# A change to a kernel

A Trainium2 kernel in Tile for eight cores. Each change is traced through the code before it is run; then its result is given, and at the end why.

## The inputs

From the reference program:

~~~python
kernel_name = 'mk_adaln_ffn_d1_seqx_r4_2280d0'
~~~

The reference program's inputs, by name, type and shape, before any split over the cores:

~~~text
x: bfloat16 [64, 64, 512]
cond_2048: bfloat16 [64, 512]
L0_cond_coupling: bfloat16 [512, 512]
L0_cond_bias: bfloat16 [512]
L0_ffn_gate_w: bfloat16 [8, 512]
L0_ffn_gate_bias: bfloat16 [8]
L0_ffn_shared_gw: bfloat16 [1408, 512]
L0_ffn_shared_dw: bfloat16 [512, 704]
L0_ffn_up_w: bfloat16 [8, 704, 512]
L0_ffn_down_w: bfloat16 [8, 512, 352]
~~~

## The kernel

This version passes the check below.

~~~python
import numpy as np
import concourse.bass as bass
from concourse import mybir
from concourse.masks import make_identity
F32 = mybir.dt.float32
BF = mybir.dt.bfloat16
U32 = mybir.dt.uint32
AF = mybir.ActivationFunctionType
OP = mybir.AluOpType
ET = mybir.EngineType
H, EPS, ALPHA, BETA, CL = 0.01, 0.08, 0.7, 0.8, 20.0
SHIFT = ALPHA / BETA
T = 64
GROUPS = [16, 16, 16, 12, 4]
ALL = [list(range(8))]
CS = [H / 2, H / 2, H, H / 6]
def linear_forms():
    e = np.eye(6)
    d, p, q, q2, q3, q4 = e
    a1, a2 = H / 2 * EPS, H * EPS
    p2 = p + a1 * (q - BETA * p)
    p3 = p + a1 * (q2 - BETA * p2)
    p4 = p + a2 * (q3 - BETA * p3)
    g1 = H / 2 * (d - p)
    d2 = q + H / 2 * (d - p2)
    d3 = q + H * (d - p3)
    en = (q2 + 2 * q3 - q) / 3 + H / 6 * (d - p4)
    pn = (p2 + 2 * p3 + p4 - p) / 3 + a2 / 6 * (q4 - BETA * p4)
    return np.stack([g1, d2, d3, en, pn])
LF = linear_forms()
U0 = LF[1, 1] / LF[1, 2]
UI = [U0, LF[0, 1], LF[1, 1], LF[2, 1]]
UO = UI[1:] + UI[:1]
KU = [-CS[s] / 3 * UI[s] ** 3 / UO[s] for s in range(4)]
KV = [k * UI[s] / UO[s] for s, k in enumerate([CS[0] + 1.0, CS[1], CS[2], CS[3] + 1.0 / 3])]
QCL = CL / abs(U0)
TB = [(0, 4), (4, 12), (12, 28), (28, 44), (44, 64)]
def input_shard_spec():
    c = ("core_a", "core_b", "hbm")
    return {"x": (c, None, None), "cond_2048": (c, None)}
class Tasks:
    def __init__(self):
        self.q = {"pe": [], "act": [], "dve": [], "pool": []}
        self.now = 0
    def add(self, eng, cost, fn, deps=(), after=()):
        t = {"cost": cost, "fn": fn, "deps": list(deps), "after": list(after), "at": None}
        self.q[eng].append(t)
        return t
    def ready(self, t):
        return all(d["at"] is not None and d["at"] < self.now for d in t["deps"]) and all(d["at"] is not None for d in t["after"])
    def run(self, eng, budget):
        Q = self.q[eng]
        i = 0
        while i < min(len(Q), 12):
            if Q[i]["cost"] <= budget and self.ready(Q[i]):
                t = Q.pop(i)
                t["fn"]()
                t["at"] = self.now
                budget -= t["cost"]
                i = 0
            else:
                i += 1
    def flush(self):
        while any(self.q.values()):
            self.now += 1
            for e in ("pe", "act", "dve", "pool"):
                self.run(e, 2000)
def kernel(tc, ins, outs):
    nc = tc.nc
    V, S, G, PE = nc.vector, nc.scalar, nc.gpsimd, nc.tensor
    x, cond, out = ins["x"], ins["cond_2048"], outs[0]
    with tc.sbuf_pool(name="const", bufs=1) as cp, tc.sbuf_pool(name="wk", bufs=3) as wk, \
         tc.sbuf_pool(name="fw", bufs=4) as fw, tc.sbuf_pool(name="grp", bufs=2) as gp, \
         tc.psum_pool(name="ps", bufs=1) as pp, tc.psum_pool(name="gu", bufs=3) as pgu, \
         tc.psum_pool(name="acc", bufs=1) as pacc, tc.psum_pool(name="misc", bufs=1) as pm:
        warm = cp.tile([128, 1], F32, name="warm")
        V.memset(warm[:], 0.0)
        S.activation(warm[:], warm[:], AF.Tanh)
        cb = cp.tile([8, 512], BF, name="cb")
        nc.gpsimd.dma_start(out=cb[:], in_=cond[:, :])
        bb = cp.tile([4, 128], BF, name="bb")
        nc.gpsimd.dma_start(out=bb[:], in_=ins["L0_cond_bias"].rearrange("(a b) -> a b", b=128))
        CT = cp.tile([128, 4, 512], BF, name="CT")
        nc.sync.dma_start_transpose(out=CT[:], in_=ins["L0_cond_coupling"][:, :])
        XT = cp.tile([128, 4, 512], BF, name="XT")
        nc.sync.dma_start_transpose(out=XT[:], in_=x[:, :, :].rearrange("b t n -> (b t) n"))
        gwb = cp.tile([8, 512], BF, name="gwb")
        nc.gpsimd.dma_start(out=gwb[:], in_=ins["L0_ffn_gate_w"][:, :])
        gbias = cp.tile([128, 8], BF, name="gbias")
        nc.gpsimd.dma_start(out=gbias[:], in_=ins["L0_ffn_gate_bias"].rearrange("(o e) -> o e", o=1).to_broadcast([128, 8]))
        SGT = cp.tile([128, 4, 1408], BF, name="SGT")
        nc.sync.dma_start_transpose(out=SGT[:], in_=ins["L0_ffn_shared_gw"][:, :])
        SDT = cp.tile([128, 6, 512], BF, name="SDT")
        for j in range(5):
            nc.sync.dma_start_transpose(out=SDT[:, j:j + 1, :], in_=ins["L0_ffn_shared_dw"][:, j * 128:j * 128 + 128])
        UPT = [cp.tile([128, 4, 704], BF, name=f"UPT{e}") for e in range(8)]
        DNT = [cp.tile([128, 3, 512], BF, name=f"DNT{e}") for e in range(8)]
        for e in range(8):
            nc.sync.dma_start_transpose(out=UPT[e][:], in_=ins["L0_ffn_up_w"][e, :, :])
            for j in range(2):
                nc.sync.dma_start_transpose(out=DNT[e][:, j:j + 1, :], in_=ins["L0_ffn_down_w"][e, :, j * 128:j * 128 + 128])
        identf = cp.tile([128, 128], F32, name="identf")
        make_identity(nc, identf[:])
        rag = cp.tile([128, 8, 4, 96], BF, name="rag")
        for e in range(8):
            nc.gpsimd.dma_start(out=rag[:, e, :, :], in_=ins["L0_ffn_down_w"][e, :, 256:352].rearrange("(a p) h -> p a h", p=128))
        rags = cp.tile([128, 4, 64], BF, name="rags")
        nc.gpsimd.dma_start(out=rags[:], in_=ins["L0_ffn_shared_dw"][:, 640:704].rearrange("(a p) h -> p a h", p=128))
        Q3 = [cp.tile([128, 4, 8, 4], F32, name=f"Q3_{i}") for i in range(6)]
        for t_ in Q3:
            V.memset(t_[:, :, :, 0], 0.0)
        DL = [cp.tile([128, 4, 32, 4], F32, name=f"DL{i}") for i in range(2)]
        for t_ in DL:
            for s in range(4):
                for c, v in enumerate((KU[s], 0.0, KV[s])):
                    V.memset(t_[:, s, :, c], float(v))
        cbf = cp.tile([8, 512], F32, name="cbf")
        V.tensor_copy(cbf[:], cb[:])
        bbf = cp.tile([4, 128], F32, name="bbf")
        V.tensor_copy(bbf[:], bb[:])
        mps = pm.tile([128, 512], F32, name="mps")
        for k in range(4):
            PE.transpose(mps[:, k * 8:k * 8 + 8], cbf[:, k * 128:(k + 1) * 128], identf[:8, :8])
        PE.transpose(mps[:, 32:36], bbf[:, :], identf[:4, :4])
        qraw0 = cp.tile([128, 4, 8], F32, name="qraw0")
        V.tensor_scalar(qraw0[:], mps[:, 0:32].rearrange("p (a b) -> p a b", a=4), float(1 / U0), 0.0, OP.mult, OP.add)
        for c in range(3):
            V.tensor_copy(Q3[0][:, :, :, c + 1], qraw0[:])
        p0 = cp.tile([128, 32], F32, name="p0")
        V.tensor_scalar(p0[:], mps[:, 0:32], -SHIFT, None, OP.add)
        RD = [float(LF[s, 0] / LF[s, 1]) for s in range(4)]
        bs = cp.tile([128, 4, 4], F32, name="bs")
        for s in range(4):
            V.tensor_scalar(bs[:, s, :], mps[:, 32:36], -SHIFT, RD[s], OP.add, OP.mult)
        DDt = [cp.tile([128, hi - lo, 4, 32], F32, name=f"DD{lo}") for lo, hi in TB]
        def dd_op(eng, blk, s, k):
            lo, hi = TB[blk]
            dst = DDt[blk][:, :, s, k * 8:k * 8 + 8].rearrange("p t b -> p b t")
            src = XT[:, k, :].rearrange("p (b t) -> p b t", t=T)[:, :, lo:hi]
            if eng is V:
                V.tensor_scalar(dst, src, RD[s], bs[:, s, k:k + 1], OP.mult, OP.add)
            else:
                S.activation(dst, src, AF.Identity, bias=bs[:, s, k:k + 1], scale=RD[s])
        for s in range(4):
            for k in range(4):
                dd_op(V, 0, s, k)
        identb = cp.tile([128, 128], BF, name="identb")
        V.tensor_copy(identb[:], identf[:])
        gwf = cp.tile([8, 512], F32, name="gwf")
        V.tensor_copy(gwf[:], gwb[:])
        gbf = cp.tile([128, 8], F32, name="gbf")
        V.tensor_copy(gbf[:], gbias[:])
        for k in range(4):
            PE.transpose(mps[:, 64 + k * 8:72 + k * 8], gwf[:, k * 128:(k + 1) * 128], identf[:8, :8])
        GWT = cp.tile([128, 4, 8], F32, name="GWT")
        V.tensor_copy(GWT[:], mps[:, 64:96].rearrange("p (a b) -> p a b", a=4))
        iota8i = cp.tile([128, 8], mybir.dt.int32, name="iota8i")
        G.iota(iota8i[:], pattern=[[1, 8]], base=0, channel_multiplier=0)
        iota8 = cp.tile([128, 8], F32, name="iota8")
        V.tensor_copy(iota8[:], iota8i[:])
        every_out = out[:, :, :].rearrange("(r b) t n -> t b r n", b=8)
        TK = Tasks()
        def weight_tasks():
            for e in range(9):
                psr = {}
                w = 96 if e < 8 else 64
                def tr(e=e, psr=psr, w=w):
                    psr["t"] = pm.tile([128, 512], BF, name="mps")
                    for a in range(4):
                        src = rag[:, e, a, :] if e < 8 else rags[:, a, :]
                        PE.transpose(psr["t"][:w, a * 128:(a + 1) * 128], src, identb[:])
                def ev(lo, e=e, psr=psr, w=w):
                    dst = DNT[e][:w, 2, lo:lo + 256] if e < 8 else SDT[:w, 5, lo:lo + 256]
                    S.activation(dst, psr["t"][:w, lo:lo + 256], AF.Copy)
                a_ = TK.add("pe", 250, tr, [prev_ev] if e else [])
                TK.add("act", 310, lambda f=ev: f(0), [a_])
                prev_ev = TK.add("act", 310, lambda f=ev: f(256), [a_])
            return prev_ev
        def ffn(t0, ts, QF):
            n = ts * 8
            L = {}
            xn = gp.tile([128, 512], BF, name="xn")
            for i in range(ts):
                nc.sync.dma_start(out=xn[i * 8:i * 8 + 8, :], in_=x[:, t0 + i, :])
            QB = gp.tile([128, 4, 128], BF, name="QB")
            for c in range(2):
                tqb = TK.add("act", 310, lambda c=c: S.activation(QB[:, 2 * c:2 * c + 2, :n], QF[:, 2 * c:2 * c + 2, :n], AF.Copy))
            def tl(nm, shape, dt=F32):
                L[nm] = gp.tile(shape, dt, name=nm)
                return L[nm]
            def gate():
                L["lg"] = pm.tile([128, 512], F32, name="mps")
                for k in range(4):
                    PE.matmul(L["lg"][:n, 0:8], QF[:, k, :n], GWT[:, k, :], start=(k == 0), stop=(k == 3))
            def gact():
                S.activation(tl("lt", [128, 8])[:n], L["lg"][:n, 0:8], AF.Tanh, scale=0.5)
                S.activation(tl("ls", [128, 8])[:n], L["lg"][:n, 0:8], AF.Silu)
                S.activation(tl("lg_", [128, 8])[:n], L["lg"][:n, 0:8], AF.Copy)
            steps = [
                ("pool", lambda: G.tensor_scalar(tl("lm", [128, 8])[:n], L["lg_"][:n], -1.0, 0.0, OP.min, OP.add)),
                ("pool", lambda: G.tensor_scalar(tl("mk", [128, 8])[:n], L["lg_"][:n], -1.0, 0.0, OP.is_lt, OP.add)),
                ("pool", lambda: G.tensor_scalar(tl("s1", [128, 8])[:n], L["lt"][:n], 0.5, 0.5, OP.mult, OP.add)),
                ("dve", lambda: V.reciprocal(tl("lr", [128, 8])[:n], L["lm"][:n])),
                ("pool", lambda: G.tensor_tensor(tl("s2", [128, 8])[:n], L["ls"][:n], L["lr"][:n], OP.mult)),
                ("pool", lambda: G.tensor_tensor(tl("s3", [128, 8])[:n], L["s2"][:n], L["s1"][:n], OP.subtract)),
                ("pool", lambda: G.tensor_tensor(tl("s4", [128, 8])[:n], L["s3"][:n], L["mk"][:n], OP.mult)),
                ("pool", lambda: G.tensor_tensor(tl("sc", [128, 8])[:n], L["s4"][:n], L["s1"][:n], OP.add)),
                ("pool", lambda: G.tensor_tensor(tl("sb", [128, 8])[:n], L["sc"][:n], gbf[:n], OP.add)),
                ("dve", lambda: V.max(tl("mx", [128, 8])[:n], L["sb"][:n])),
                ("dve", lambda: V.max_index(tl("mi", [128, 8], U32)[:n], L["mx"][:n], L["sb"][:n])),
                ("dve", lambda: V.tensor_copy(tl("mif", [128, 2])[:n], L["mi"][:n, 0:2])),
                ("dve", lambda: V.scalar_tensor_tensor(tl("o1", [128, 8])[:n], iota8[:n], L["mif"][:n, 0:1], L["sc"][:n], OP.is_equal, OP.mult)),
                ("dve", lambda: V.scalar_tensor_tensor(tl("o2", [128, 8])[:n], iota8[:n], L["mif"][:n, 1:2], L["sc"][:n], OP.is_equal, OP.mult)),
                ("pool", lambda: G.tensor_tensor(tl("ws", [128, 8])[:n], L["o1"][:n], L["o2"][:n], OP.add)),
                ("dve", lambda: V.reduce_sum(tl("wsum", [128, 1])[:n], L["ws"][:n], axis=mybir.AxisListType.X)),
                ("dve", lambda: V.reciprocal(tl("wr", [128, 1])[:n], L["wsum"][:n])),
                ("dve", lambda: V.tensor_scalar(tl("we", [128, 8], BF)[:n], L["ws"][:n], L["wr"][:n, 0:1], None, OP.mult)),
            ]
            tg0 = TK.add("pe", 400, gate, [tqb] + ([self_prev["misc"]] if self_prev["misc"] else []))
            tga = TK.add("act", 300, gact, [tg0])
            jobs = []
            for j in range(6):
                w = 128 if j < 5 else 64
                jobs.append((SGT, 704 + j * 128, j * 128, w, SDT[:w, j, :], None))
            for e in range(8):
                for j in range(3):
                    w = 128 if j < 2 else 96
                    jobs.append((UPT[e], j * 128, 352 + j * 128, w, DNT[e][:w, j, :], e))
            nj = len(jobs)
            st = [dict() for _ in jobs]
            dn_t = []
            def down_task(i, W, w, dn, e):
                def down():
                    if i == 0:
                        L["acc"] = pacc.tile([128, 512], F32, name="acc")
                    if i == 0:
                        PE.matmul(L["acc"][:n, :], identb[:n, :n], xn[:n, :], start=True, stop=False)
                    PE.matmul(L["acc"][:n, :], st[i]["h"][:w, :n], dn, start=False, stop=(i == nj - 1))
                deps = [st[i]["th"]]
                if i == 0 and self_prev["acc"]:
                    deps.append(self_prev["acc"])
                st[i]["td"] = TK.add("pe", 264, down, deps, [st[i - 1]["td"]] if i else [])
            rt = {}
            def routing():
                prev, peng = tga, "act"
                for eng, f in steps:
                    t_ = TK.add(eng, 75 if eng == "dve" else 150, f, [prev] if eng != peng else [], [prev] if eng == peng else [])
                    prev, peng = t_, eng
                tl("WE", [128, 8, 128], BF)
                tcp = prev
                for hf in range(2):
                    def wmm(hf=hf):
                        L["wps"] = pm.tile([128, 512], F32, name="mps")
                        for e in range(4):
                            ee = hf * 4 + e
                            PE.matmul(L["wps"][:, e * 128:e * 128 + n], L["we"][:n, ee:ee + 1].to_broadcast([n, 128]), identb[:n, :n], start=True, stop=True)
                    tm_ = TK.add("pe", 220, wmm, [tcp])
                    for e2 in range(2):
                        def wcp(hf=hf, e2=e2):
                            S.activation(L["WE"][:, hf * 4 + e2 * 2:hf * 4 + e2 * 2 + 2, :n],
                                         L["wps"][:].rearrange("p (a b) -> p a b", a=4)[:, e2 * 2:e2 * 2 + 2, :n], AF.Copy)
                        tcp = TK.add("act", 310, wcp, [tm_])
                self_prev["misc"] = tcp
                rt["tWE"] = tcp
            LAG = 3
            for i, (W, go, uo, w, dn, e) in enumerate(jobs):
                if i == 2:
                    routing()
                d0 = [tqb]
                hist = self_prev["h"]
                if len(hist) >= 3:
                    d0.append(hist[-3])
                def mmp(hf, k0, i=i, W=W, os=(go, uo), w=w):
                    if hf == 0 and k0 == 0:
                        st[i]["gu"] = pgu.tile([128, 2, 128], F32, name="gu")
                    o = os[hf]
                    for k in range(k0, k0 + 2):
                        PE.matmul(st[i]["gu"][:w, hf, :n], W[:, k, o:o + w], QB[:, k, :n], start=(k == 0), stop=(k == 3))
                t2 = None
                for hf in range(2):
                    for k0 in (0, 2):
                        t2 = TK.add("pe", 132, lambda hf=hf, k0=k0, f=mmp: f(hf, k0), d0, [t2] if t2 else ([self_prev["gu"]] if self_prev["gu"] else []))
                self_prev["gu"] = t2
                def act(i=i, w=w):
                    st[i]["sg"] = fw.tile([128, 128], BF, name="sg")
                    S.activation(st[i]["sg"][:w, :n], st[i]["gu"][:w, 0, :n], AF.Silu)
                t3 = TK.add("act", 160, act, [t2])
                def hmul(lo, hi, i=i, w=w):
                    if lo == 0:
                        st[i]["h"] = fw.tile([128, 128], BF, name="h")
                    V.tensor_tensor(st[i]["h"][:w, lo:hi], st[i]["sg"][:w, lo:hi], st[i]["gu"][:w, 1, lo:hi], OP.mult)
                hs, h2s = self_prev["hc"], self_prev["h2c"]
                t4 = TK.add("dve", 200, lambda f=hmul: f(0, n), [t3], [hs[-4]()] if len(hs) >= 4 else [])
                self_prev["h"].append(t4)
                st[i]["th"] = t4
                if e is not None:
                    def wmul(i=i, w=w, e=e):
                        h2 = fw.tile([128, 128], BF, name="h2")
                        G.tensor_tensor(h2[:w, :n], st[i]["h"][:w, :n], L["WE"][:w, e, :n], OP.mult)
                        st[i]["h"] = h2
                    st[i]["th"] = tw = TK.add("pool", 383, wmul, [t4, rt["tWE"]], [h2s[-4]()] if len(h2s) >= 4 else [])
                    h2s.append(lambda i=i: st[i]["td"])
                    hs.append(lambda tw=tw: tw)
                else:
                    hs.append(lambda i=i: st[i]["td"])
                if i >= LAG:
                    down_task(i - LAG, *[jobs[i - LAG][a] for a in (0, 3, 4, 5)])
            for i in range(nj - LAG, nj):
                down_task(i, *[jobs[i][a] for a in (0, 3, 4, 5)])
            last = st[nj - 1]["td"]
            res = tl("res", [128, 512], BF)
            for c in range(2):
                lastd = TK.add("act", 270, lambda c=c: S.activation(res[:n, c * 256:(c + 1) * 256], L["acc"][:n, c * 256:(c + 1) * 256], AF.Copy), [last])
            self_prev["acc"] = lastd
            def send():
                every = gp.tile([128, 8, 512], BF, name="every")
                with tc.collective(replica_groups=ALL, shared_outs=[every[:n]], sems=1) as cc:
                    (recv,) = cc.sems
                    inc = cc.remote_dma_broadcast_einops(every[:n], res[:n], remote_sem=recv, repeat="R p f -> S p R f")
                    cc.wait_inc(recv, inc, acquire=[every[:n]])
                for i in range(ts):
                    nc.sync.dma_start(out=every_out[t0 + i], in_=every[i * 8:i * 8 + 8, :, :])
            TK.add("pool", 300, send, [lastd])
        self_prev = {"misc": None, "acc": None, "h": [], "gu": None, "hc": [], "h2c": []}
        CH = [(0, 1), (1, 2), (2, 4)]
        with tc.manual_schedule(engines={ET.PE, ET.Activation, ET.DVE, ET.Pool}):
            ddt = {b_: [TK.add("act", 300 if b_ > 1 else 250, lambda b_=b_, s=s, k=k: dd_op(S, b_, s, k)) for s in range(4) for k in range(4)] for b_ in (1, 2)}
            self_prev["misc"] = weight_tasks()
            ddt.update({b_: [TK.add("act", 310, lambda b_=b_, s=s, k=k: dd_op(S, b_, s, k)) for s in range(4) for k in range(4)] for b_ in (3, 4)})
            def sc(nm, src, c):
                t_ = wk.tile([128, 32], F32, name=nm)
                S.activation(t_[:], src, AF.Copy, scale=float(c))
                return t_
            def add(nm, a, b):
                t_ = wk.tile([128, 32], F32, name=nm)
                G.tensor_tensor(t_[:], a, b, OP.add)
                return t_
            def vec(q3_):
                return q3_[:, :, :, 1].rearrange("p a b -> p (a b)")
            def drive(t):
                b_ = [i for i, (lo, hi) in enumerate(TB) if lo <= t < hi][0]
                return DDt[b_][:, t - TB[b_][0], :, :]
            def first_d(t, p):
                if t < T:
                    for b_, lst in ddt.items():
                        if TB[b_][0] == t:
                            for k_ in lst:
                                if k_["at"] is None:
                                    TK.q["act"].remove(k_)
                                    k_["fn"]()
                                    k_["at"] = TK.now
                    G.tensor_tensor(DL[t % 2][:, 0, :, 3], p[:], drive(t)[:, 0, :], OP.add)
            q3 = Q3[0]
            qi = 1
            p = p0
            thsrc = qraw0
            t0 = 0
            first_d(0, p0)
            for ts in GROUPS:
                QF = gp.tile([128, 4, 128], F32, name="QF", bufs=3)
                for t in range(t0, t0 + ts):
                    D = DL[t % 2]
                    for s in range(4):
                        TK.now += 1
                        th = []
                        for lo, hi in CH:
                            th_ = wk.tile([128, hi - lo, 8], BF, name=f"th{lo}")
                            src = thsrc[:, lo:hi, :] if s == 0 else q3[:, lo:hi, :, 1]
                            S.activation(th_[:], src, AF.Tanh, scale=float(UI[s]))
                            th += [th_[:, i, :] for i in range(hi - lo)]
                        qv = vec(q3)
                        if s == 0:
                            qbase = q3
                            pD = wk.tile([128, 3, 32], F32, name="pD")
                            G.tensor_tensor(pD[:], p[:].unsqueeze(1).to_broadcast([128, 3, 32]), drive(t)[:, 1:4, :], OP.add)
                            G.tensor_tensor(D[:, 1, :, 3], pD[:, 0, :], qv, OP.add)
                            pc = sc("pc", p[:], LF[4, 1])
                            aq3 = sc("aq3", qv, LF[2, 2] * U0 / UI[3])
                            cq = sc("cq", qv, LF[4, 2] * U0)
                            g4 = sc("g4", pD[:, 2, :], LF[3, 1] / U0)
                            aq4 = sc("aq4", qv, LF[3, 2])
                        elif s == 1:
                            x1 = sc("x1", qv, LF[2, 3] * UI[1] / UI[3])
                            x2 = sc("x2", qv, LF[3, 3] * UI[1] / U0)
                            x3 = sc("x3", qv, LF[4, 3] * UI[1])
                            if t > 0:
                                S.activation(QFp[:, :, qcol:qcol + 8], qbase[:, :, :, 1], AF.Copy, scale=float(U0))
                        elif s == 2:
                            y1 = sc("y1", qv, LF[3, 4] * UI[2] / U0)
                            y2 = sc("y2", qv, LF[4, 4] * UI[2])
                        TK.run("act", (0, 170, 400, 630)[s])
                        As = wk.tile([128, 4, 8, 4], F32, name="As")
                        Af, qf = (a.rearrange("p a b c -> p (a b c)") for a in (As[:], q3[:]))
                        dfl = D[:, s, :, :].rearrange("p a b -> p (a b)")
                        for lo in (0, 64):
                            V.tensor_tensor_scan(Af[:, lo:lo + 64], qf[:, lo:lo + 64], dfl[:, lo:lo + 64], 0.0, OP.mult, OP.add)
                            if s == 3 and lo == 0:
                                pa = wk.tile([128, 32], F32, name="pa")
                                V.scalar_tensor_tensor(pa[:], qv, float(LF[4, 5] * UI[3]), P2[:], OP.mult, OP.add)
                        if s == 3:
                            p = wk.tile([128, 32], F32, name="pn")
                            V.tensor_scalar(p[:], pa[:], CL - SHIFT, -CL - SHIFT, OP.min, OP.max)
                        TK.run("dve", (0, 205, 205, 0)[s])
                        if s == 1:
                            t3 = add("t3", pD[:, 1, :], aq3[:])
                            e0 = add("e0", g4[:], aq4[:])
                            P0 = add("P0", pc[:], cq[:])
                            G.tensor_tensor(D[:, 2, :, 3], t3[:], x1[:], OP.add)
                            e1 = add("e1", e0[:], x2[:])
                            P1 = add("P1", P0[:], x3[:])
                        elif s == 2:
                            G.tensor_tensor(D[:, 3, :, 3], e1[:], y1[:], OP.add)
                            P2 = add("P2", P1[:], y2[:])
                            TK.run("pool", 410)
                        elif s == 3:
                            TK.run("pool", 500)
                            first_d(t + 1, p)
                        icw = [pp.tile([128, 4, hi - lo, 8], F32, name=f"ic{lo}") for lo, hi in CH]
                        ic = [a[:, 0, :, :] for a in icw]
                        def dst(m):
                            return icw[m][:, :, 0, :] if m < 2 else icw[2][:, :, m - 2, :]
                        def mm(m, k):
                            PE.matmul(dst(m), CT[:, k, m * 128:(m + 1) * 128], th[k].unsqueeze(1).to_broadcast([128, 4, 8]), start=(k == 0 and m != 3), stop=(k == 3), skip_group_check=True)
                        for k in range(2):
                            for m in range(4):
                                mm(m, k)
                        for m in range(4):
                            for k in (2, 3):
                                mm(m, k)
                        TK.run("pe", 490)
                        if s < 3:
                            qn = Q3[qi % 6]
                            qi += 1
                            for i, (lo, hi) in enumerate(CH):
                                w = (hi - lo) * 8
                                icf = ic[i].rearrange("p a b -> p (a b)")
                                V.scalar_tensor_tensor(qn[:, lo:hi, :, 1:4].rearrange("p a b c -> p (a b) c"),
                                                       icf.unsqueeze(2).to_broadcast([128, w, 3]), float(CS[s] / UO[s]),
                                                       As[:, lo:hi, :, 3].rearrange("p a b -> p (a b)").unsqueeze(2).to_broadcast([128, w, 3]), OP.mult, OP.add)
                            q3 = qn
                        else:
                            qraw = wk.tile([128, 4, 8], F32, name="qraw")
                            for i, (lo, hi) in enumerate(CH):
                                V.scalar_tensor_tensor(qraw[:, lo:hi, :], ic[i], float(CS[s] / UO[s]), As[:, lo:hi, :, 3], OP.mult, OP.add)
                            qn = Q3[qi % 6]
                            qi += 1
                            for lo, hi in ((0, 2), (2, 4)):
                                V.tensor_scalar(qn[:, lo:hi, :, 1:4].rearrange("p a b c -> p (a b) c"),
                                                qraw[:, lo:hi, :].rearrange("p a b -> p (a b)").unsqueeze(2).to_broadcast([128, 16, 3]), float(QCL), -float(QCL), OP.min, OP.max)
                            q3 = qn
                            thsrc = qraw
                            QFp, qcol = QF, (t - t0) * 8
                if t == T - 1:
                    S.activation(QFp[:, :, qcol:qcol + 8], q3[:, :, :, 1], AF.Copy, scale=float(U0))
                TK.now += 1
                print("TASKS", t0, {k: (len(v), sum(a["cost"] for a in v)) for k, v in TK.q.items()}, flush=True)
                pend = (t0, ts, QF)
                t0 += ts
                if t == T - 1:
                    ffn(*pend)
                else:
                    ffn(*pend)
            TK.flush()
~~~

## The check

Each version is built for the chip and then run in the instruction-level simulator with its race detector on. The run must end, and the outputs must be finite and agree with the reference within bounds. A version can fail by a data race, a semaphore race, a deadlock, NaN or inf, wrong values, a read of memory that it has not written, or a refusal by the build. The simulator fills memory that was never written with NaN and refuses most reads of bytes that still belong to an earlier tile. Tile gives a tile its slot at its first write; tiles of one tag take their slots in the order in which the code first writes them, while other ready work may be reordered; a deadlock over slots is found when the kernel is built. The race detector takes semaphore waits and drains, with what follows from them, as order. Queue order serves between TensorE's matmuls and transposes, except in the row-tile case below; on another engine it does not order a compute instruction's write after an earlier compute instruction's read, whatever the distance. It also counts as data races, when nothing orders them, two engines on one PSUM bank and 32-partition quadrant, reads included; two matmuls from different row tiles of one tiling mode into one bank and quadrant; and two Pool instructions in which different Q7 cores both read or both write the same 16 partitions, the cores being counted from each operand's start partition. A wait on an engine's compute instruction covers its earlier compute instructions. Most reads of SBUF or PSUM bytes last written under another tensor's name are refused, padding included.

## Change 1, to the kernel above

~~~diff
--- before.py
+++ after.py
@@ -11,7 +11,7 @@
 H, EPS, ALPHA, BETA, CL = 0.01, 0.08, 0.7, 0.8, 20.0
 SHIFT = ALPHA / BETA
 T = 64
-GROUPS = [16, 16, 16, 12, 4]
+GROUPS = [16, 15, 14, 11, 8]
 ALL = [list(range(8))]
 CS = [H / 2, H / 2, H, H / 6]
 def linear_forms():
@@ -64,7 +64,7 @@
         while any(self.q.values()):
             self.now += 1
             for e in ("pe", "act", "dve", "pool"):
-                self.run(e, 2000)
+                self.run(e, 700)
 def kernel(tc, ins, outs):
     nc = tc.nc
     V, S, G, PE = nc.vector, nc.scalar, nc.gpsimd, nc.tensor
@@ -91,21 +91,18 @@
         SGT = cp.tile([128, 4, 1408], BF, name="SGT")
         nc.sync.dma_start_transpose(out=SGT[:], in_=ins["L0_ffn_shared_gw"][:, :])
         SDT = cp.tile([128, 6, 512], BF, name="SDT")
-        for j in range(5):
-            nc.sync.dma_start_transpose(out=SDT[:, j:j + 1, :], in_=ins["L0_ffn_shared_dw"][:, j * 128:j * 128 + 128])
+        for j in range(6):
+            c0 = min(j * 128, 576)
+            nc.sync.dma_start_transpose(out=SDT[:, j:j + 1, :], in_=ins["L0_ffn_shared_dw"][:, c0:c0 + 128])
         UPT = [cp.tile([128, 4, 704], BF, name=f"UPT{e}") for e in range(8)]
         DNT = [cp.tile([128, 3, 512], BF, name=f"DNT{e}") for e in range(8)]
         for e in range(8):
             nc.sync.dma_start_transpose(out=UPT[e][:], in_=ins["L0_ffn_up_w"][e, :, :])
-            for j in range(2):
-                nc.sync.dma_start_transpose(out=DNT[e][:, j:j + 1, :], in_=ins["L0_ffn_down_w"][e, :, j * 128:j * 128 + 128])
+            for j in range(3):
+                c0 = min(j * 128, 224)
+                nc.sync.dma_start_transpose(out=DNT[e][:, j:j + 1, :], in_=ins["L0_ffn_down_w"][e, :, c0:c0 + 128])
         identf = cp.tile([128, 128], F32, name="identf")
         make_identity(nc, identf[:])
-        rag = cp.tile([128, 8, 4, 96], BF, name="rag")
-        for e in range(8):
-            nc.gpsimd.dma_start(out=rag[:, e, :, :], in_=ins["L0_ffn_down_w"][e, :, 256:352].rearrange("(a p) h -> p a h", p=128))
-        rags = cp.tile([128, 4, 64], BF, name="rags")
-        nc.gpsimd.dma_start(out=rags[:], in_=ins["L0_ffn_shared_dw"][:, 640:704].rearrange("(a p) h -> p a h", p=128))
         Q3 = [cp.tile([128, 4, 8, 4], F32, name=f"Q3_{i}") for i in range(6)]
         for t_ in Q3:
             V.memset(t_[:, :, :, 0], 0.0)
@@ -158,24 +155,11 @@
         G.iota(iota8i[:], pattern=[[1, 8]], base=0, channel_multiplier=0)
         iota8 = cp.tile([128, 8], F32, name="iota8")
         V.tensor_copy(iota8[:], iota8i[:])
+        G.memset(SDT[0:64, 5, :], 0.0)
+        for e in range(8):
+            G.memset(DNT[e][0:32, 2, :], 0.0)
         every_out = out[:, :, :].rearrange("(r b) t n -> t b r n", b=8)
         TK = Tasks()
-        def weight_tasks():
-            for e in range(9):
-                psr = {}
-                w = 96 if e < 8 else 64
-                def tr(e=e, psr=psr, w=w):
-                    psr["t"] = pm.tile([128, 512], BF, name="mps")
-                    for a in range(4):
-                        src = rag[:, e, a, :] if e < 8 else rags[:, a, :]
-                        PE.transpose(psr["t"][:w, a * 128:(a + 1) * 128], src, identb[:])
-                def ev(lo, e=e, psr=psr, w=w):
-                    dst = DNT[e][:w, 2, lo:lo + 256] if e < 8 else SDT[:w, 5, lo:lo + 256]
-                    S.activation(dst, psr["t"][:w, lo:lo + 256], AF.Copy)
-                a_ = TK.add("pe", 250, tr, [prev_ev] if e else [])
-                TK.add("act", 310, lambda f=ev: f(0), [a_])
-                prev_ev = TK.add("act", 310, lambda f=ev: f(256), [a_])
-            return prev_ev
         def ffn(t0, ts, QF):
             n = ts * 8
             L = {}
@@ -220,22 +204,21 @@
             tga = TK.add("act", 300, gact, [tg0])
             jobs = []
             for j in range(6):
-                w = 128 if j < 5 else 64
-                jobs.append((SGT, 704 + j * 128, j * 128, w, SDT[:w, j, :], None))
+                o = min(j * 128, 576)
+                jobs.append((SGT, 704 + o, o, SDT[:, j, :], None))
             for e in range(8):
                 for j in range(3):
-                    w = 128 if j < 2 else 96
-                    jobs.append((UPT[e], j * 128, 352 + j * 128, w, DNT[e][:w, j, :], e))
+                    o = min(j * 128, 224)
+                    jobs.append((UPT[e], o, 352 + o, DNT[e][:, j, :], e))
             nj = len(jobs)
             st = [dict() for _ in jobs]
-            dn_t = []
-            def down_task(i, W, w, dn, e):
+            def down_task(i):
+                dn = jobs[i][3]
                 def down():
                     if i == 0:
                         L["acc"] = pacc.tile([128, 512], F32, name="acc")
-                    if i == 0:
                         PE.matmul(L["acc"][:n, :], identb[:n, :n], xn[:n, :], start=True, stop=False)
-                    PE.matmul(L["acc"][:n, :], st[i]["h"][:w, :n], dn, start=False, stop=(i == nj - 1))
+                    PE.matmul(L["acc"][:n, :], st[i]["h"], dn, start=False, stop=(i == nj - 1))
                 deps = [st[i]["th"]]
                 if i == 0 and self_prev["acc"]:
                     deps.append(self_prev["acc"])
@@ -262,51 +245,75 @@
                         tcp = TK.add("act", 310, wcp, [tm_])
                 self_prev["misc"] = tcp
                 rt["tWE"] = tcp
-            LAG = 3
-            for i, (W, go, uo, w, dn, e) in enumerate(jobs):
-                if i == 2:
+            last_group = t0 + ts == T
+            hist, hfree, h2free = self_prev["h"], self_prev["hc"], self_prev["h2c"]
+            def after(lst, k):
+                return [f() for f in lst[-k]] if len(lst) >= k else []
+            for pr in range(nj // 2):
+                i0 = 2 * pr
+                if pr == 1:
                     routing()
-                d0 = [tqb]
-                hist = self_prev["h"]
-                if len(hist) >= 3:
-                    d0.append(hist[-3])
-                def mmp(hf, k0, i=i, W=W, os=(go, uo), w=w):
-                    if hf == 0 and k0 == 0:
-                        st[i]["gu"] = pgu.tile([128, 2, 128], F32, name="gu")
-                    o = os[hf]
+                P = {}
+                def mmp(it, hf, k0, i0=i0, P=P):
+                    if (it, hf, k0) == (0, 0, 0):
+                        P["gu"] = pgu.tile([128, 2, 2, 128], F32, name="gu")
+                    W, o = jobs[i0 + it][0], jobs[i0 + it][1 + hf]
                     for k in range(k0, k0 + 2):
-                        PE.matmul(st[i]["gu"][:w, hf, :n], W[:, k, o:o + w], QB[:, k, :n], start=(k == 0), stop=(k == 3))
-                t2 = None
-                for hf in range(2):
-                    for k0 in (0, 2):
-                        t2 = TK.add("pe", 132, lambda hf=hf, k0=k0, f=mmp: f(hf, k0), d0, [t2] if t2 else ([self_prev["gu"]] if self_prev["gu"] else []))
+                        PE.matmul(P["gu"][:, hf, it, :n], W[:, k, o:o + 128], QB[:, k, :n], start=(k == 0), stop=(k == 3))
+                d0 = [tqb] + hist[-3:-2]
+                t2 = self_prev["gu"]
+                for it in range(2):
+                    for hf in range(2):
+                        for k0 in (0, 2):
+                            t2 = TK.add("pe", 132, lambda a=(it, hf, k0), f=mmp: f(*a), d0, [t2] if t2 else [])
                 self_prev["gu"] = t2
-                def act(i=i, w=w):
-                    st[i]["sg"] = fw.tile([128, 128], BF, name="sg")
-                    S.activation(st[i]["sg"][:w, :n], st[i]["gu"][:w, 0, :n], AF.Silu)
-                t3 = TK.add("act", 160, act, [t2])
-                def hmul(lo, hi, i=i, w=w):
-                    if lo == 0:
-                        st[i]["h"] = fw.tile([128, 128], BF, name="h")
-                    V.tensor_tensor(st[i]["h"][:w, lo:hi], st[i]["sg"][:w, lo:hi], st[i]["gu"][:w, 1, lo:hi], OP.mult)
-                hs, h2s = self_prev["hc"], self_prev["h2c"]
-                t4 = TK.add("dve", 200, lambda f=hmul: f(0, n), [t3], [hs[-4]()] if len(hs) >= 4 else [])
-                self_prev["h"].append(t4)
-                st[i]["th"] = t4
-                if e is not None:
-                    def wmul(i=i, w=w, e=e):
-                        h2 = fw.tile([128, 128], BF, name="h2")
-                        G.tensor_tensor(h2[:w, :n], st[i]["h"][:w, :n], L["WE"][:w, e, :n], OP.mult)
-                        st[i]["h"] = h2
-                    st[i]["th"] = tw = TK.add("pool", 383, wmul, [t4, rt["tWE"]], [h2s[-4]()] if len(h2s) >= 4 else [])
-                    h2s.append(lambda i=i: st[i]["td"])
-                    hs.append(lambda tw=tw: tw)
+                def silu(P=P):
+                    P["sg"] = fw.tile([128, 2, 128], BF, name="sg")
+                    S.activation(P["sg"][:, :, :n], P["gu"][:, 0, :, :n], AF.Silu)
+                def ucopy(P=P):
+                    P["ub"] = fw.tile([128, 2, 128], BF, name="ub")
+                    S.activation(P["ub"][:, :, :n], P["gu"][:, 1, :, :n], AF.Copy)
+                ta = TK.add("act", 270, silu, [t2], hist[-4:-3])
+                tb = TK.add("act", 270, ucopy, [t2], hist[-4:-3])
+                def hmul(P=P, i0=i0):
+                    P["h"] = fw.tile([128, 2, 128], BF, name="h")
+                    V.tensor_tensor(P["h"][:, :, :n], P["sg"][:, :, :n], P["ub"][:, :, :n], OP.mult)
+                    for it in range(2):
+                        st[i0 + it]["h"] = P["h"][:, it, :n]
+                t4 = TK.add("dve", 200, hmul, [ta, tb], after(hfree, 4))
+                hist.append(t4)
+                e0, e1 = jobs[i0][4], jobs[i0 + 1][4]
+                if e0 is None:
+                    st[i0]["th"] = st[i0 + 1]["th"] = t4
+                    hfree.append([lambda it=it: st[it]["td"] for it in (i0, i0 + 1)])
                 else:
-                    hs.append(lambda i=i: st[i]["td"])
-                if i >= LAG:
-                    down_task(i - LAG, *[jobs[i - LAG][a] for a in (0, 3, 4, 5)])
-            for i in range(nj - LAG, nj):
-                down_task(i, *[jobs[i][a] for a in (0, 3, 4, 5)])
+                    def wmul(eng, lo, hi, P=P, i0=i0, es=(e0, e1)):
+                        if lo == 0:
+                            P["h2"] = fw.tile([128, 2, 128], BF, name="h2")
+                        if hi - lo == 1:
+                            we = L["WE"][:, es[lo]:es[lo] + 1, :n]
+                        elif es[0] == es[1]:
+                            we = L["WE"][:, es[0]:es[0] + 1, :n].to_broadcast([128, 2, n])
+                        else:
+                            we = L["WE"][:, es[0]:es[0] + 2, :n]
+                        eng.tensor_tensor(P["h2"][:, lo:hi, :n], P["h"][:, lo:hi, :n], we, OP.mult)
+                        for it in range(lo, hi):
+                            st[i0 + it]["h"] = P["h2"][:, it, :n]
+                    if last_group:
+                        tw = TK.add("dve", 200, lambda f=wmul: f(V, 0, 2), [rt["tWE"]], after(h2free, 4) + [t4])
+                        st[i0]["th"] = st[i0 + 1]["th"] = tw
+                        hfree.append([lambda tw=tw: tw])
+                    else:
+                        tw = TK.add("pool", 400, lambda f=wmul: f(G, 0, 1), [t4, rt["tWE"]], after(h2free, 4))
+                        tw2 = TK.add("pool", 400, lambda f=wmul: f(G, 1, 2), [t4, rt["tWE"]], [tw])
+                        st[i0]["th"], st[i0 + 1]["th"] = tw, tw2
+                        hfree.append([lambda tw=tw2: tw])
+                    h2free.append([lambda it=it: st[it]["td"] for it in (i0, i0 + 1)])
+                if pr >= 1:
+                    down_task(i0 - 2)
+                    down_task(i0 - 1)
+            down_task(nj - 2)
+            down_task(nj - 1)
             last = st[nj - 1]["td"]
             res = tl("res", [128, 512], BF)
             for c in range(2):
@@ -324,9 +331,10 @@
         self_prev = {"misc": None, "acc": None, "h": [], "gu": None, "hc": [], "h2c": []}
         CH = [(0, 1), (1, 2), (2, 4)]
         with tc.manual_schedule(engines={ET.PE, ET.Activation, ET.DVE, ET.Pool}):
-            ddt = {b_: [TK.add("act", 300 if b_ > 1 else 250, lambda b_=b_, s=s, k=k: dd_op(S, b_, s, k)) for s in range(4) for k in range(4)] for b_ in (1, 2)}
-            self_prev["misc"] = weight_tasks()
-            ddt.update({b_: [TK.add("act", 310, lambda b_=b_, s=s, k=k: dd_op(S, b_, s, k)) for s in range(4) for k in range(4)] for b_ in (3, 4)})
+            ddt = {}
+            for b_ in range(1, 5):
+                ddt[b_] = [TK.add(("act", "dve")[k % 2], (310, 200)[k % 2], lambda b_=b_, s=s, k=k: dd_op((S, V)[k % 2], b_, s, k))
+                           for s in range(4) for k in range(4)]
             def sc(nm, src, c):
                 t_ = wk.tile([128, 32], F32, name=nm)
                 S.activation(t_[:], src, AF.Copy, scale=float(c))
@@ -346,7 +354,7 @@
                         if TB[b_][0] == t:
                             for k_ in lst:
                                 if k_["at"] is None:
-                                    TK.q["act"].remove(k_)
+                                    [q_.remove(k_) for q_ in TK.q.values() if k_ in q_]
                                     k_["fn"]()
                                     k_["at"] = TK.now
                     G.tensor_tensor(DL[t % 2][:, 0, :, 3], p[:], drive(t)[:, 0, :], OP.add)
@@ -355,6 +363,7 @@
             p = p0
             thsrc = qraw0
             t0 = 0
+            pend = None
             first_d(0, p0)
             for ts in GROUPS:
                 QF = gp.tile([128, 4, 128], F32, name="QF", bufs=3)
@@ -383,12 +392,15 @@
                             x1 = sc("x1", qv, LF[2, 3] * UI[1] / UI[3])
                             x2 = sc("x2", qv, LF[3, 3] * UI[1] / U0)
                             x3 = sc("x3", qv, LF[4, 3] * UI[1])
-                            if t > 0:
-                                S.activation(QFp[:, :, qcol:qcol + 8], qbase[:, :, :, 1], AF.Copy, scale=float(U0))
                         elif s == 2:
                             y1 = sc("y1", qv, LF[3, 4] * UI[2] / U0)
                             y2 = sc("y2", qv, LF[4, 4] * UI[2])
-                        TK.run("act", (0, 170, 400, 630)[s])
+                            if t > 0:
+                                S.activation(QFp[:, :, qcol:qcol + 8], qbase[:, :, :, 1], AF.Copy, scale=float(U0))
+                                if pend:
+                                    ffn(*pend)
+                                    pend = None
+                        TK.run("act", (0, 280, 285, 620)[s])
                         As = wk.tile([128, 4, 8, 4], F32, name="As")
                         Af, qf = (a.rearrange("p a b c -> p (a b c)") for a in (As[:], q3[:]))
                         dfl = D[:, s, :, :].rearrange("p a b -> p (a b)")
@@ -450,14 +462,10 @@
                             q3 = qn
                             thsrc = qraw
                             QFp, qcol = QF, (t - t0) * 8
-                if t == T - 1:
-                    S.activation(QFp[:, :, qcol:qcol + 8], q3[:, :, :, 1], AF.Copy, scale=float(U0))
-                TK.now += 1
                 print("TASKS", t0, {k: (len(v), sum(a["cost"] for a in v)) for k, v in TK.q.items()}, flush=True)
                 pend = (t0, ts, QF)
                 t0 += ts
-                if t == T - 1:
-                    ffn(*pend)
-                else:
-                    ffn(*pend)
+            S.activation(QFp[:, :, qcol:qcol + 8], q3[:, :, :, 1], AF.Copy, scale=float(U0))
+            TK.now += 1
+            ffn(*pend)
             TK.flush()
~~~

### Trace

1. The diff, hunk by hunk:
   - `GROUPS` becomes [16, 15, 14, 11, 8], sum 64, so `n` is 128, 120, 112, 88, 64.
   - The flush budget goes from 2000 to 700.
   - `SDT` and `DNT` get an overlapping last transpose (columns 576.. and 224..). `rag`, `rags` and `weight_tasks` go, and Pool memsets of `SDT[0:64, 5]` and `DNT[e][0:32, 2]` come in.
   - Jobs are all 128 wide and run in pairs. `gu` becomes [128,2,2,128] F32, `sg`, `h`, `h2` double, and the tag `ub` is new.
   - The last group's `wmul` runs on VectorE.
   - `ddt` is split over ACT and DVE.
   - The `QFp` copy moves from s==1 to s==2, and `ffn` is called there.

2. Does the overlap count a row twice? For `SDT`, j=5 loads columns 576..703 and j=4 loads 512..639. Rows 0..63 of j=5 repeat 576..639, and `G.memset(SDT[0:64, 5, :], 0.0)` clears exactly those. `DNT` j=2 holds 224..351, and rows 0..31 repeat 224..255 of j=1, cleared likewise. The gate and up columns match: 704+576+128 = 1408, 352+224+128 = 704. The repeated `h` rows are finite and meet zeros. The memset follows the transpose in the code, on bytes of the same tile, so Tile orders the two writes and later matmul reads. All memsets start at partition 0, so each core keeps its own partitions.

3. PSUM: `gu` holds 2·2·128·4 = 2048 bytes, one bank, three buffers. With `ic0`, `ic1`, `ic2`, `acc` and `mps` that is 3+3+1+1 = 8 banks, the full set. Does `start` in one quarter spoil another? Tasks run (0,0,0), (0,0,2), (0,1,0)... chained by `[t2]`, so each quarter finishes k=3 before the next start. The Trainium skill (PSUM) says `first_mm` clears bits over the whole bank but not data, so finished quarters survive.

4. Slots of `gu`: pair 3 takes pair 0's slot. `hist[-3:-2]` is empty up to length 2 and gives pair 0's `t4` at length 3. That `hmul` depends on `ta` and `tb`, the only readers of the bank. Only ACT reads a finished bank now, and PE is writing others.

5. Slots of `sg`, `ub`, `h`, `h2`, four each. Pair 4's `silu` and `ucopy` wait for `hist[-4:-3]` = pair 0's `hmul`. `h` waits for `hfree[-4]`: the two `td` for shared pairs, `tw2` or `tw` for expert ones, and `tw2` follows `tw`. At pair `pr`, `td` exists up to pair pr-2, so the lambdas of pr-4 resolve. Across groups `down_task(nj - 2)` and `down_task(nj - 1)` complete the list.

6. Pairs: nj = 30, 15 pairs. Pairs 0..2 are shared; pair 3 is experts (0,0), pair 4 (0,1), pair 5 (1,1), pair 14 (7,7). The slice `es[0]:es[0] + 2` fits only neighbouring experts, which is what occurs. `WE` comes from `rt["tWE"]`, set at pr==1, before pair 3 is created.

7. Can the task queues stall? Every dependency names a task created earlier, so the oldest unissued task is at the head of its queue with dependencies met. The largest cost is 400, below 490 on PE, 410 on Pool, 700 in flush; 310 fits ACT's 620 at s==3. `flush` ends.

8. Can a slot wait on a later instruction? `QB` has two buffers and `tqb` has no dependency. For group 4 it shares with group 2. The ACT queue holds 39 tasks of group 3 ahead of it and the window is 12, so some `silu` of group 3 was issued; that followed group 3's `gu`, chained after all `gu` of group 2. The last readers precede. `WE` gets the same order from the Pool queue: routing of g stands behind 24 `wmul` tasks of g-1. `QF` has three slots; QF(4) is first written at t=57, gate(1) near t=35.

9. `xn` is written by `nc.sync` in `ffn`, outside the manual engines. xn(4) shares with xn(2), read by down 0 of group 2. Pool does two `wmul` per step, about 12 to 14 steps a group, so group 1's accumulator is free near t=50 and that read is issued before t=63.

10. The moved `QFp` copy: at s==2 of t, `qbase` is still the tile of s==0, and only two newer `Q3` tiles of six were written. `QFp` and `qcol` hold the previous step. At t=16 the copy fills column 15 of QF(0), then `ffn(*pend)` is called, so `tqb` follows on ACT. After the loop the last column is copied from `q3` before the last `ffn`. All n columns are written.

11. `ddt`: DVE costs 200 at s==1 and s==2, two per step; ACT two per step at s==3. By t=4 the eight and eight of block 1 are out; `first_d` issues any remainder from whichever queue holds it, before the read by `drive`.

12. Odd sizes: with n=120 or 88, operands start at partition 0 and K or M is merely short. With n=64 the first `acc` matmul uses K=64, the rest K=128, all from row 0, in PE order. The broadcast passes `every[:n]` with `inc` returned by the call; 120 and 88 partitions are not multiples of 16. The lines that settle such shapes inside that call are not printed; nothing printed forbids them.

13. Last group on VectorE: `h2` takes two bf16 SBUF inputs starting at partition 0, one with a step-0 broadcast, legal there. `h2` of group 4 waits `h2free[-4]`, so at most four are live even beside group 3's tail.

14. Values: `ub` rounds the up half to bf16 before the product, a small relative error beside bf16 `h`. SBUF: `rag` and `rags` free 6656 bytes against about 5 KiB added.

15. Forecast: no fault met. The riskiest new access is the shared `gu` bank, closed by the chained `[t2]` and `hist[-3:-2]`; the remaining doubt is the 120- and 88-partition broadcast. A pass is expected.

Verdict before the run: it passes the check (chance of passing: 76 in 100).

### Result

The version passed the check.

## Why change 1 passed

A near version read memory that it had not written, or went out of bounds:

~~~text
concourse.bass_interp.WorkerFailure: Worker process crashed during simulation: 1 (exit code 1), 2 (exit code 1), 3 (exit code 1), 4 (exit code 1), 5 (exit code 1), 6 (exit code 1), 7 (exit code 1), 8 (exit code 1)
Worker 1 raised RuntimeError: Attempt to read data for sbuf tensor QF_304 (id: 56) accessed memory that's partially uninitialized
(The other workers' errors are in this exception's `raised`, and on stderr.)
~~~

From that version to this one:

~~~diff
--- before.py
+++ after.py
@@ -364,4 +364,5 @@
             thsrc = qraw0
             t0 = 0
+            pend = None
             first_d(0, p0)
             for ts in GROUPS:
@@ -395,7 +396,10 @@
                             y1 = sc("y1", qv, LF[3, 4] * UI[2] / U0)
                             y2 = sc("y2", qv, LF[4, 4] * UI[2])
-                        elif t > 0:
-                            S.activation(QFp[:, :, qcol:qcol + 8], qbase[:, :, :, 1], AF.Copy, scale=float(U0))
-                        TK.run("act", (0, 280, 400, 545)[s])
+                            if t > 0:
+                                S.activation(QFp[:, :, qcol:qcol + 8], qbase[:, :, :, 1], AF.Copy, scale=float(U0))
+                                if pend:
+                                    ffn(*pend)
+                                    pend = None
+                        TK.run("act", (0, 280, 285, 620)[s])
                         As = wk.tile([128, 4, 8, 4], F32, name="As")
                         Af, qf = (a.rearrange("p a b c -> p (a b c)") for a in (As[:], q3[:]))
@@ -459,13 +463,9 @@
                             thsrc = qraw
                             QFp, qcol = QF, (t - t0) * 8
-                if t == T - 1:
-                    S.activation(QFp[:, :, qcol:qcol + 8], q3[:, :, :, 1], AF.Copy, scale=float(U0))
-                TK.now += 1
                 print("TASKS", t0, {k: (len(v), sum(a["cost"] for a in v)) for k, v in TK.q.items()}, flush=True)
                 pend = (t0, ts, QF)
                 t0 += ts
-                if t == T - 1:
-                    ffn(*pend)
-                else:
-                    ffn(*pend)
+            S.activation(QFp[:, :, qcol:qcol + 8], q3[:, :, :, 1], AF.Copy, scale=float(U0))
+            TK.now += 1
+            ffn(*pend)
             TK.flush()
~~~

The easiest place to break is the last 8 columns of each group's `QF`. The last step's state is copied only in the next step (for the last group, after the loop), while the `tqb` tasks read `QF[:, 2 * c:2 * c + 2, :n]`, all columns. `TK.add` gives `tqb` no dependency on that copy, so only its place in program order protects it.

In the near version `ffn(*pend)` ran at the end of the group and the copy sat in `elif t > 0`, which is s == 3. `TK.run("act", (0, 280, 400, 545)[s])` offers 400 at s == 2, enough for `tqb` at 310. The 32 `ddt` tasks on ACT go out two per step and are gone after t = 15, so at t = 16 the first `tqb` is emitted at s == 2, before the copy. The message, a partially uninitialized read of `QF_304`, fits that; it does not name the group.

Here the copy at s == 2 comes directly before `ffn(*pend)`, with `pend` set at group end, and the last group is copied after the loop before its own `ffn(*pend)`. In the kernel before the change the copy stood at s == 1, ahead of `TK.run("act", (0, 170, 400, 630)[s])`, and 0 and 170 are below 310.

The rule comes from the code and the message: a read emitted before its write finds unwritten bytes.

The trace in hindsight. The forecast was right. Step 10 decided it: it places the copy before `ffn(*pend)`, both at t = 16 and after the loop. One estimate is too early: the 12 to 14 steps a group in step 9 leave out routing, whose Pool tasks stand behind the earlier group's `wmul` tasks and whose chain through Pool, DVE, PE and ACT takes several steps more. By the budgets group 1's accumulator is free about t = 56, not t = 50, which is still before t = 63. Recounted: eight PSUM banks, 39 ACT tasks per group, 6656 bytes freed against 5120 added, and block 1 issued as eight plus eight by t = 4. Step 15 ranks the `gu` bank above the `QF` copy, where the near version actually failed. The timings "near t=35" in step 8, and "near t=50" and "12 to 14 steps" in step 9, are estimates; step 12 left the 120- and 88-partition broadcast to lines that are not printed. The pass settles those doubts for this checker only; not run on a chip.

To carry over. When a change moves a deferred copy or the call that queues its reader, check that every write of the reader's range is emitted before the first budget that can issue the reader, unless the task list carries that dependency.
